# A change to a kernel

A Trainium2 kernel in raw Bass. Each change is traced through the code before it is run; then its result is given, and at the end why.

## The inputs

The reference program's inputs, by name, type and shape:

~~~text
x: float32 [8, 256, 256]
ctx_1024: float32 [8, 256, 256]
g_xattn: float32 [2]
g_ffn: float32 [2]
L0_ffn_gate_w: float32 [32, 256]
L0_ffn_gate_bias: float32 [32]
L0_ffn_w_gate: float32 [32, 128, 256]
L0_ffn_w_up: float32 [32, 128, 256]
L0_ffn_w_down: float32 [32, 256, 128]
L0_ffn_sh_gate: float32 [256, 256]
L0_ffn_sh_up: float32 [256, 256]
L0_ffn_sh_down: float32 [256, 256]
L1_xattn_Wq: float32 [256, 256]
L1_xattn_bq: float32 [256]
L1_xattn_Wk: float32 [256, 256]
L1_xattn_bk: float32 [256]
L1_xattn_Wv: float32 [256, 256]
L1_xattn_bv: float32 [256]
L1_xattn_Wo: float32 [256, 256]
L1_xattn_bo: float32 [256]
L1_ffn_gate_w: float32 [2, 256]
L1_ffn_w1: float32 [2, 256, 1024]
L1_ffn_b1: float32 [2, 1024]
L1_ffn_w2: float32 [2, 1024, 256]
L1_ffn_b2: float32 [2, 256]
L1_ffn_sw1: float32 [256, 1024]
L1_ffn_sb1: float32 [1024]
L1_ffn_sw2: float32 [1024, 256]
L1_ffn_sb2: float32 [256]
~~~

## The kernel

This version passes the check below. Parts that the changes do not touch are left out, as marked.

~~~python
from contextlib import ExitStack
import concourse.bass as bass
from concourse import mybir
F32 = mybir.dt.float32
F16 = mybir.dt.float16
BF16 = mybir.dt.bfloat16
I32 = mybir.dt.int32
ALU = mybir.AluOpType
ACT = mybir.ActivationFunctionType
AX = mybir.AxisListType
ds = bass.ds
P = 128
B, S, D = 8, 256, 256
TOK = B * S
NT = TOK // P
KC = D // P
CH = 512
NC = TOK // CH
CT = CH // P
E, INNER, GROUPS, TOP_GROUPS, TOP_K = 32, 128, 8, 4, 8
PER_GROUP = E // GROUPS
SHARED = 2
NE = E + SHARED
EW = 3 * D
HEADS, DH, WINDOW = 16, 16, 64
# ... lines 26 to 28 left out
UB = HIDDEN // P
SU = 2 * P
STEPS2 = TOK // SU + 1
# ... lines 32 to 45 left out
TILES = TOK * TOP_K // P + E
TPAIRS = TILES // 2
BODY = 4
BODIES = TPAIRS // BODY
EPAD = 6
RAWS = 5
# ... lines 52 to 63 left out
        self.engine, self.sem, self.at = engine, sem, 0
    def inc(self, ins):
        ins.then_inc(self.sem, 1)
        self.at = self.at + 1
        return ins
    def wait(self):
        self.engine.wait_ge(self.sem, self.at)
def since(engine, sem, count):
    if not isinstance(count, int) or count > 0:
        engine.wait_ge(sem, count)
def flat(t):
    return t[:, :, :].rearrange("p a n -> p (a n)")
def one(a):
    return a.rearrange("p a n -> p (a n)")
def two_layers(nc, x, ctx_in, ctxT_in, wexp, wrest, rows_in, cols_in, out):
    st = ExitStack()
    with st:
        def sb(name, shape, dt=F32):
            return st.enter_context(nc.sbuf_tensor(name, shape, dt))
        def sem(name):
            return st.enter_context(nc.semaphore(name))
# ... lines 85 to 91 stand in the diff
        rows = sb("rows", [P, ROWS])
        cols = sb("cols", [P, COLS])
        tg = sb("tg", [P, 4])
        tgw = sb("tgw", [P, 4])
        ident = sb("ident", [P, D])
# ... lines 97 to 105 left out
        tB = sb("tB", [P, NT])
# ... lines 107 to 109 left out
        HT = sb("HT", [P, 2 * KC * TOK], F16)
# ... lines 111 to 126 left out
        H_hi = sb("H_hi", [P, 4, CH], F16)
        H_lo = sb("H_lo", [P, 4, CH], F16)
        identh = sb("identh", [P, P], F16)
        toks = sb("toks", [P, NT])
# ... lines 131 to 137 stand in the diff
        slot4 = sb("slot4", [P, 4])
        waiter = sb("waiter", [P, 1])
# ... lines 140 to 142 left out
        qa = sb("qa", [P, 3, 4 * S], F16)
# ... lines 144 to 155 left out
        score, sc, w8, lg = (router[:, n * 512:n * 512 + 512] for n in range(4))
        g_room = router[:, 2048:3072].rearrange("p (a n) -> p a n", a=8)
# ... lines 158 to 163 left out
        slots = lg
        tiles_i, tiles_f, tiles_sum, first_slot = (
            sc[:, 0:32].bitcast(I32), sc[:, 32:64], sc[:, 64:96], sc[:, 96:128])
        over, ecol, all_one = (router[:, 3968:4032].rearrange("p (g e) -> p g e", g=2), router[:, 4032:4034],
# ... lines 168 to 170 left out
        H16 = big[:, 2 * E * EW - 16384:2 * E * EW - 8192].rearrange("p (c n) -> p c n", c=NT)
        wide = one(headsel[:, :, :]).bitcast(F16)
        tile_no, before, ones16 = wide[:, 0:8 * TILES], wide[:, 8 * TILES:8 * TILES + P], \
# ... lines 174 to 199 left out
        H2 = big[:, 2 * REST:2 * REST + 2 * KC * TOK].rearrange("p (q h n) -> p q h n", q=B, h=2)
        G2 = [t.rearrange("p (h n) -> p h n", h=2) for t in [qa[:, n, :] for n in range(3)] + [ew_raw[:, 0, 0:CH].bitcast(F16)]]
        X2 = one(sT_hi).bitcast(F32).rearrange("p (q h n) -> p q h n", q=4, h=2)
# ... lines 203 to 209 stand in the diff
        rows_st = flat(H_hi)[:, 1024:2048].bitcast(F32).rearrange("p (h d) -> p h d", h=2)
        gT = flat(stage).bitcast(F16).rearrange("p (q n) -> p q n", q=2)
        raw = [ew_raw[:, 0, :], ew_raw[:, 1, :], pc_raw[:, 0:EW]] + \
            [one(qa[:, :, :]).bitcast(F32)[:, n * EW:n * EW + EW] for n in range(2)]
        piece_room = ([pc_raw[:, :], one(ew_raw[:, :, :])[:, 0:PW]] * 2
                      + [one(ew_raw[:, :, :])[:, 0:PW]] + [flat(TM)[:, n * PW:n * PW + PW] for n in range(3)]
# ... lines 216 to 230 left out
        def both_spans(t):
            first = spans(t)
# ... lines 233 to 252 left out
        ps = st.enter_context(nc.psum_tensor("ps", [P, 8, 512], F32))
        ps16 = [ps[:, n, :].bitcast(F16) for n in range(8)]
# ... lines 255 to 274 left out
        raw_loaded = [sem(f"raw_loaded{n}") for n in range(RAWS)]
        raw_hi_done = sem("raw_hi_done")
        raw_split = [sem(f"raw_split{n}") for n in range(RAWS)]
        pc_loaded = [sem(f"pc_loaded{n}") for n in range(6)]
        pc_hi_done, pc_split = sem("pc_hi_done"), sem("pc_split")
        rows_hi_done, rows_lo_done, h_stored = sem("rows_hi_done"), sem("rows_lo_done"), sem("h_stored")
        mask_done, ranked = sem("mask_done"), sem("ranked")
        ecol_ready, erow_turned, offs_ready = sem("ecol_ready"), sem("erow_turned"), sem("offs_ready")
        list_ready, ones_used = sem("list_ready"), sem("ones_used")
# ... lines 284 to 286 left out
        g_turned, gt_done, h_turned, ht_done = sem("g_turned"), sem("gt_done"), sem("h_turned"), sem("ht_done")
# ... lines 288 to 294 stand in the diff
        down_done, added = sem("down_done"), sem("added")
# ... lines 296 to 311 left out
        r2_hi_done, r2_lo_done, x3_stored = sem("r2_hi_done"), sem("r2_lo_done"), sem("x3_stored")
# ... lines 313 to 319 stand in the diff
        EVICT_AT = {8: 6, 9: 7}
# ... lines 321 to 360 left out
        def within(b):
            return not isinstance(b, int) or b < B
        block = st.enter_context(nc.Block())
        @block.sync
        def _(sp):
            sp.dma_start(rows[:, :], rows_in.broadcast_to([P, ROWS])).then_inc(rows_loaded, 16)
            for q in range(4):
                sp.dma_start(TM[:, 4 * q:4 * q + 4, :], ctx_in[:, 4 * q:4 * q + 4, :]).then_inc(ctx_loaded[q], 16)
                sp.dma_start(X[:, 4 * q:4 * q + 4, :], x[:, 4 * q:4 * q + 4, :]).then_inc(x_in[q], 16)
            sp.dma_start(cols[:, :], cols_in).then_inc(cols_loaded, 16)
            for m in range(RAWS):
# ... lines 372 to 384 stand in the diff
                    .then_inc(pc_loaded[room_sem(n)], 16)
            def store_y(s, q):
                sp.wait_ge(y_done, s + 1)
                sp.dma_start(y_rows[ds(s * 2 * P, 2 * P), :].rearrange("(j p) n -> p j n", j=2),
                             Y[:, q, :].rearrange("p (j n) -> p j n", j=2)).then_inc(y_stored[q], 16)
            for n in range(RAWS):
                sp.wait_ge(raw_split[n], (NE - 1 - n) // RAWS + 1)
            load_piece(0, 0)
# ... lines 393 to 399 stand in the diff
                    store_y(i * BODY + q, q)
# ... lines 401 to 403 left out
            sp.wait_ge(ctx_split, 2)
# ... lines 405 to 408 left out
            def store_rows2(n):
                sp.wait_ge(r2_lo_done, n + 1)
                sp.dma_start(h2_rows.rearrange("(p t) n -> p t n", t=NT)[:, 2 * n:2 * n + 2, :],
                             H2[:, n, :, :]).then_inc(h_stored, 16)
            for n in range(B):
                if n == B - 2:
                    sp.wait_ge(y_added, 1)
                    sp.dma_start(x3_rows[:, 0:CT, :], X[:, 0:CT, :]).then_inc(x3_stored, 16)
                store_rows2(n)
            for c in range(1, NC):
                sp.wait_ge(y_added, c + 1)
                sp.dma_start(x3_rows[:, CT * c:CT * c + CT, :], X[:, CT * c:CT * c + CT, :]).then_inc(x3_stored, 16)
        @block.gpsimd
        def _(pool):
# ... lines 423 to 425 left out
            nc.gpsimd.affine_select(out=ident[:, 0:P], in_=ident[:, 0:P], pattern=[[-1, P]], base=0,
                                    channel_multiplier=1, compare_op=ALU.not_equal, fill=1.0).then_inc(ident_ready, 1)
            nc.gpsimd.memset(halfs[:, :], -0.5)
            pool.wait_ge(ident_ready, 1)
            nc.gpsimd.tensor_copy(identb[:, :], ident[:, 0:P]).then_inc(consts_ready, 1)
# ... lines 431 to 436 left out
            for qt in range(2):
                v = maskb[:, qt, :].rearrange("p (h q) -> p h q", h=2)
                step.inc(nc.gpsimd.affine_select(out=v, in_=v, pattern=[[0, 2], [-1, SPAN]],
                                                 base=WINDOW * (1 + qt), channel_multiplier=1,
                                                 compare_op=ALU.is_ge, fill=NEG))
                step.wait()
                step.inc(nc.gpsimd.affine_select(out=v, in_=v, pattern=[[0, 2], [1, SPAN]],
                                                 base=WINDOW * (1 - qt), channel_multiplier=-1,
                                                 compare_op=ALU.is_ge, fill=NEG))
            step.wait()
            step.inc(nc.gpsimd.affine_select(out=slot4[:, :], in_=slot4[:, :], pattern=[[-32, 4]], base=-16,
                                             channel_multiplier=1, compare_op=ALU.is_ge, fill=0.0))
            step.wait()
            nc.gpsimd.affine_select(out=slot4[:, :], in_=slot4[:, :], pattern=[[32, 4]], base=31,
                                    channel_multiplier=-1, compare_op=ALU.is_ge, fill=0.0).then_inc(consts_ready, 1)
# ... lines 452 to 463 left out
            def head_selector():
                step.inc(nc.gpsimd.memset(nm_sel, 0.0))
                step.wait()
                for row in range(0, P, GRP):
                    if row % 32 < 2 * GRP:
                        step.inc(nc.gpsimd.affine_select(out=nm_sel, in_=nm_sel, pattern=[[-1, GRP], [0, P]], base=-row,
                                                         channel_multiplier=1, compare_op=ALU.not_equal, fill=1.0))
                        step.wait()
            def rows_lo(n):
                pool.wait_ge(rows_hi_done, n + 1)
                nc.gpsimd.tensor_tensor(H16[:, 2 * n:2 * n + 2, D:2 * D], R[:, 2 * n:2 * n + 2, :],
                                        H16[:, 2 * n:2 * n + 2, 0:D], ALU.subtract).then_inc(rows_lo_done, 1)
            def set_lo(m):
                hi, lo = set_home(m)
                pool.wait_ge(raw_hi_done, m + 1)
                nc.gpsimd.tensor_tensor(lo, raw[m % RAWS], hi, ALU.subtract).then_inc(raw_split[m % RAWS], 1)
# ... lines 480 to 483 left out
            def list_constants():
# ... lines 485 to 490 stand in the diff
                nc.gpsimd.iota(tile_no, pattern=[[8, TILES // 8], [0, TOP_K], [1, 8]], base=0, channel_multiplier=0,
                               allow_small_or_imprecise_dtypes=True)
# ... lines 493 to 495 left out
                nc.gpsimd.tensor_copy(identh[:, :], ident[:, 0:P])
                step.inc(nc.gpsimd.affine_select(out=before, in_=before, pattern=[[1, P]], base=0,
                                                 channel_multiplier=-1, compare_op=ALU.is_gt, fill=0.0))
# ... lines 499 to 506 left out
            pool.wait_ge(h_stored, 64)
# ... lines 508 to 514 left out
                set_lo(m)
            pool.wait_ge(list_ready, 1)
# ... lines 517 to 546 stand in the diff
            def values_lo(b, par):
                pool.wait_ge(v_hi_done, b + 1)
                nc.gpsimd.tensor_tensor(V2[par][:, :, HV:HV + DH], vt.rearrange("p (n d) -> p n d", d=DH),
                                        V2[par][:, :, 0:DH], ALU.subtract).then_inc(v_ready, 1)
            def add_bias(b):
                pool.wait_ge(turns[1].rows_ready, b + 1)
                xb = X[:, 2 * b:2 * b + 2, :]
                nc.gpsimd.tensor_tensor(xb, xb, tgb[:, 0, :].unsqueeze(1).broadcast_to([P, 2, D]), ALU.add)\
                    .then_inc(bias_added, 1)
            def rows2_lo(n):
                pool.wait_ge(r2_hi_done, n + 1)
                t, at = rows_home(n)
# ... lines 559 to 570 stand in the diff
                if b == B - 2:
                    inverse_root(5 + B, 0, FIRST_TILES)
                if b == B - 1:
# ... lines 574 to 596 stand in the diff
                pool.wait_ge(ctx_split, 2)
                pool.wait_ge(pc_split, PIECES)
                step.inc(nc.gpsimd.memset(before2, 1.0))
                step.inc(nc.gpsimd.memset(ones2, 1.0))
                step.inc(nc.gpsimd.iota(lane2, pattern=[[1, P]], base=0, channel_multiplier=0,
                                        allow_small_or_imprecise_dtypes=True))
# ... lines 603 to 606 left out
                step.inc(nc.gpsimd.affine_select(out=before2, in_=before2, pattern=[[1, P]], base=0,
                                                 channel_multiplier=-1, compare_op=ALU.is_gt, fill=0.0))
# ... lines 609 to 628 left out
            def fetch_rows(s):
                if s >= 4:
                    pool.wait_ge(turns[2].turned, B + s - 3)
                for h in range(2):
                    nc.gpsimd.indirect_dma_start(
                        out=G2[s % 4][:, h, :], out_offset=None, in_=h2_rows,
                        in_offset=bass.IndirectOffsetOnAxis(ap=list2[:, 2 * s + h:2 * s + h + 1], axis=0))\
                        .then_inc(g_loaded[s % 4], 16)
            x3_flat = x3_rows.rearrange("p t d -> (p t) d")
# ... lines 638 to 644 stand in the diff
                        in_offset=bass.IndirectOffsetOnAxis(ap=list2[:, 2 * s + h:2 * s + h + 1], axis=0))\
                        .then_inc(z_moved[s % 4], 16)
            def store_x(s):
                pool.wait_ge(y_added, NC + s + 1)
                for h in range(2):
                    nc.gpsimd.indirect_dma_start(
                        out=out_flat if s else x3_flat,
                        out_offset=bass.IndirectOffsetOnAxis(ap=list2[:, 2 * s + h:2 * s + h + 1], axis=0),
                        in_=X2[:, s % 4, h, :], in_offset=None).then_inc(z_moved[s % 4], 16)
            pool.wait_ge(route_step, LIST_OUT)
            pool.wait_ge(h_stored, ROWS_BASE + 16 * B)
            for s in range(4):
                fetch_rows(s)
            pool.wait_ge(x3_stored, 16 * NC)
# ... lines 659 to 665 stand in the diff
                if s + 4 < STEPS2:
                    fetch_rows(s + 4)
                store_x(s)
# ... lines 669 to 675 stand in the diff
            nc.scalar.activation(tg[:, :], rows[:, R_G:R_G + 4], ACT.Tanh).then_inc(tanh_ready, 1)
# ... lines 677 to 681 left out
            nc.scalar.activation(gw_hi[:, :], cols[:, C_GW:C_GW + KC * E], ACT.Copy, scale=WS).then_inc(gw_split, 1)
            def set_hi(m):
                r = raw[m % RAWS]
                act.wait_ge(raw_loaded[m % RAWS], 16 * (m // RAWS) + 16)
# ... lines 686 to 755 left out
            def tile_turned(s, q):
                act.wait_ge(g_turned, s + 1)
                since(act, gu_done, s - 1)
                nc.scalar.activation(gT[:, q % 2, :], ps16[q % 2], ACT.Copy).then_inc(gt_done, 1)
# ... lines 760 to 770 left out
            def tile_step(i, q):
                s = i * BODY + q
                tile_turned(s, q)
                if later(i) or q >= 1:
                    tile_silu(s - 1, q - 1)
                    tile_hidden_hi(s - 1, q - 1)
# ... lines 777 to 803 left out
            def key(b, half):
                act.wait_ge(k_done, 2 * b + half + 1)
# ... lines 806 to 920 left out
        def _(dve):
# ... lines 922 to 1025 left out
            def set_lo(m):
                hi, lo = set_home(m)
                dve.wait_ge(raw_hi_done, m + 1)
                nc.vector.scalar_tensor_tensor(lo, raw[m % RAWS], WS, hi, ALU.mult, ALU.subtract)\
                    .then_inc(raw_split[m % RAWS], 1)
# ... lines 1031 to 1102 left out
            def expert_mask():
                nc.vector.tensor_scalar(chosen, w8, 0.1 * NEG, None, ALU.is_lt).then_inc(mask_done, 1)
                step.inc(nc.vector.scalar_tensor_tensor(w8, w8, 0.1 * NEG, score, ALU.is_lt, ALU.mult))
                step.wait()
                step.inc(nc.vector.tensor_reduce(tA[:, :], w8.rearrange("p (t e) -> p t e", e=E), AX.X, ALU.add))
                step.wait()
                step.inc(nc.vector.tensor_scalar(tA[:, :], tA[:, :], 1e-20, None, ALU.add))
                step.wait()
                step.inc(nc.vector.reciprocal(tB[:, :], tA[:, :]))
# ... lines 1112 to 1117 stand in the diff
                dve.wait_ge(consts_ready, LISTS)
                step.inc(nc.vector.tensor_scalar(tiles_i, ps[:, 2, 0:E], P - 1.0, None, ALU.add))
# ... lines 1120 to 1130 left out
                by_tile = slots.rearrange("p (t e) -> p t e", e=E)
                step.inc(nc.vector.tensor_tensor(by_tile, ps[:, 0, :].rearrange("p (t e) -> p t e", e=E),
                                                 first_slot.unsqueeze(1).broadcast_to([P, NT, E]), ALU.add))
                for g in range(2):
                    step.inc(nc.vector.tensor_scalar(over[:, g, :], tiles_sum, row_no[:, g:g + 1], None, ALU.is_le))
                step.wait()
# ... lines 1137 to 1143 stand in the diff
                step.wait()
                step.inc(nc.vector.tensor_scalar(slot_of[:, :], flat(tops), 1.0, None, ALU.subtract))
                step.wait()
                step.inc(nc.vector.tensor_scalar(a_i, slot_of[:, :], 7, None, ALU.arith_shift_right))
                step.inc(nc.vector.tensor_scalar(b_i, slot_of[:, :], P - 1, None, ALU.bitwise_and))
# ... lines 1149 to 1154 left out
            def token_list():
                for t in range(NT):
                    w = slice(t * TOP_K * 8, (t + 1) * TOP_K * 8)
                    since(dve, ones_used, t - 1)
                    nc.vector.tensor_tensor(one_b[t % 2].rearrange("p c k j -> p c (k j)"),
                                            lane_no.rearrange("p (c n) -> p c n", c=P // 8),
                                            at_pos[:, w].unsqueeze(1).broadcast_to([P, P // 8, TOP_K * 8]),
                                            ALU.is_equal).then_inc(one_b_ready, 1)
                    nc.vector.tensor_tensor(one_a[t % 2].rearrange("p c k j -> p c (k j)"),
                                            tile_no.rearrange("p (c n) -> p c n", c=TILES // 8),
                                            at_tile[:, w].unsqueeze(1).broadcast_to([P, TILES // 8, TOP_K * 8]),
# ... lines 1166 to 1183 stand in the diff
                    xt = X[:, c * CT + t, :]
                    last = nc.vector.scalar_tensor_tensor(
                        xt, ps[:, 4 + 2 * (c % 2) + t // 2, (t % 2) * D:(t % 2) * D + D], tgw[:, 2:3], xt,
                        ALU.mult, ALU.add)
                last.then_inc(added, 1)
# ... lines 1189 to 1212 left out
            def more_constants():
                step.inc(nc.vector.tensor_tensor(gd[:, :], cols[:, C_GD + 1:C_GD + 4:2], cols[:, C_GD:C_GD + 3:2],
                                                 ALU.subtract))
                step.wait()
                step.inc(nc.vector.tensor_scalar(gd[:, :], gd[:, :], WS, None, ALU.mult))
                step.wait()
                step.inc(nc.vector.tensor_copy(gd_hi[:, :], gd[:, :]))
                step.inc(nc.vector.tensor_scalar(floor[:, :], cols[:, C_B1 + UB:C_B1 + 3 * UB], 0.0, None, ALU.max))
                step.wait()
                nc.vector.tensor_tensor(gd_lo[:, :], gd[:, :], gd_hi[:, :], ALU.subtract).then_inc(gd_ready, 1)
                step.inc(nc.vector.tensor_copy(floor_hi[:, :], floor[:, :]))
                step.wait()
                nc.vector.tensor_tensor(floor_lo[:, :], floor[:, :], floor_hi[:, :], ALU.subtract)\
                    .then_inc(gd_ready, 1)
                nc.vector.tensor_scalar(bq4[:, :], cols[:, C_BQ:C_BQ + 4], 0.25, None, ALU.mult)
                nc.vector.tensor_copy(bkc[:, :], cols[:, C_BK:C_BK + 4])
                nc.vector.tensor_scalar(tgb[:, 0, :], rows[:, R_BO:R_BO + D], tg[:, 1:2], None, ALU.mult)
                step.inc(nc.vector.tensor_tensor(tgb[:, 1, :], rows[:, R_B2:R_B2 + D], rows[:, R_B2 + D:R_B2 + 2 * D],
                                                 ALU.add))
                step.wait()
                step.inc(nc.vector.tensor_tensor(tgb[:, 1, :], tgb[:, 1, :], rows[:, R_B2 + 2 * D:R_B2 + 3 * D], ALU.add))
                step.wait()
                nc.vector.tensor_scalar(tgb[:, 1, :], tgb[:, 1, :], tg[:, 3:4], None, ALU.mult).then_inc(bias_rows, 1)
                dve.wait_ge(consts_ready, SLOT4)
                nc.vector.tensor_reduce(slotm[:, :], slot4[:, :], AX.X, ALU.add, negate=True)
# ... lines 1238 to 1250 left out
            def tile_hidden_turned(s, q):
# ... lines 1252 to 1261 stand in the diff
                    tile_gated(s - 1, q - 1)
                if later(i) or q >= 3:
                    tile_out(s - 3, q - 3, i if q >= 3 else i - 1)
                if later(i) or q >= 2:
# ... lines 1266 to 1285 stand in the diff
            piece_lo(0)
            piece_lo(1)
            for n in range(2):
                dve.wait_ge(ctx_hi_done, n + 1)
                w = slice(n * TOK, n * TOK + TOK)
# ... lines 1291 to 1307 left out
            def values_out(b):
                dve.wait_ge(v_done, b + 1)
                since(dve, v_ready, b)
                nc.vector.scalar_tensor_tensor(
                    vt.rearrange("p (k n) -> p k n", k=2), ps[:, value_bank(b), :].rearrange("p (k n) -> p k n", k=2), 1.0 / WS,
                    rows[:, R_BV:R_BV + D].unsqueeze(1).broadcast_to([P, 2, D]), ALU.mult, ALU.add).then_inc(v_out, 1)
            def maxima(b, n):
# ... lines 1315 to 1318 left out
                nc.vector.tensor_reduce(o, ps[:, a:a + 2, 0:2 * SPAN].rearrange("p a (g q) -> p a g q", g=2),
                                        AX.X, ALU.max, negate=True).then_inc(max_done, 1)
# ... lines 1321 to 1334 left out
            def half_context(b, half):
                dve.wait_ge(av_done, 8 * b + 4 * half + 4)
# ... lines 1337 to 1341 left out
                dve.wait_ge(av_read, 2 * b + half + 1)
# ... lines 1343 to 1360 left out
                                        ALU.subtract).then_inc(nm_hi_done, 1)
# ... lines 1362 to 1378 stand in the diff
                moments(2 * b, 2 * b + 2)
            def query_shift(b):
                dve.wait_ge(rstd_ready, 5 + b)
                w = ds(2 * b, 2)
# ... lines 1383 to 1388 left out
            def attend(b, par):
                for n in range(8):
                    if within(b + 1):
                        maxima(b + 1, n)
                    if n == 7 and within(b + 1):
# ... lines 1394 to 1396 left out
                    if n >= 2:
# ... lines 1398 to 1405 stand in the diff
                        values_out(b + 1)
                    if n == 4 and within(b + 2):
# ... lines 1408 to 1432 left out
                if within(b + 2):
                    split_queries(b + 2, par)
                half_context(b, 1)
            def floor_row():
                dve.wait_ge(floor_done, 1)
# ... lines 1438 to 1456 stand in the diff
                    piece_lo(8 + n)
# ... lines 1458 to 1473 left out
            def add_shared2(c):
                dve.wait_ge(d_done, UB * c + UB)
                dve.wait_ge(bias2_added, c + 1)
                for t in range(CT):
                    xt = X[:, CT * c + t, :]
# ... lines 1479 to 1525 left out
            def slots2_parts():
# ... lines 1527 to 1539 left out
                nc.vector.tensor_scalar(offs2, choice[0:1, :], float(ECOLS), None, ALU.mult).then_inc(route_step, 1)
                step.wait()
            def hot_rows(a, z):
                for t in range(a, z):
                    nc.vector.tensor_scalar(token_hot[:, t, :], lane2, pos2_f[:, t:t + 1], tok2[:, t:t + 1],
                                            ALU.is_equal, ALU.mult).then_inc(route_step, 1)
# ... lines 1546 to 1561 left out
            def list_out():
                dve.wait_ge(gate_step, LISTED)
                nc.vector.tensor_copy(list2, ps[:, 2, 4 * NT:4 * NT + 2 * STEPS2]).then_inc(route_step, 1)
# ... lines 1565 to 1578 left out
            def turn2_lo(k):
                dve.wait_ge(turns[2].turned, B + k + 1)
                since(dve, h_done, FIRST + UB * (k - 1))
                nc.vector.tensor_copy(gT2[:, k % 2, KC:2 * KC, :], ps[:, 2, :].rearrange("p (k n) -> p k n", k=KC))\
# ... lines 1583 to 1589 stand in the diff
            for n in range(LAST):
# ... lines 1591 to 1633 left out
        def _(pe):
# ... lines 1635 to 1663 left out
            def gate_up(u):
                c, s = unit(u)
                c = slice(c * CH, c * CH + CH)
                pe.wait_ge(raw_split[s], 1)
# ... lines 1668 to 1714 left out
            for t in range(NT - 1):
                rest = NT - 1 - t
                last = nc.tensor.matmul(ps[:, 0, (t + 1) * E:NT * E].rearrange("p (t e) -> p t e", e=E), ones16,
                                        chosen[:, t * E:t * E + E].unsqueeze(1).broadcast_to([P, rest, E]),
                                        start=False, stop=(t == NT - 2), skip_group_check=True)
# ... lines 1720 to 1727 stand in the diff
                for k in range(TOP_K):
                    last = nc.tensor.matmul(ps[:, 1, 0:TILES].rearrange("p (c j) -> p c j", j=8),
                                            token_b[t % 2][:, k, :], one_a[t % 2][:, :, k, :],
                                            start=(t + k == 0), stop=(t == NT - 1 and k == TOP_K - 1))
# ... lines 1732 to 1735 left out
            def tile_turn(s, q):
                pe.wait_ge(g_loaded[q], 32 * ((s - q) // BODY) + 32 if isinstance(s, int) else 8 * (s - q) + 32)
                since(pe, gt_done, s - 1)
                for part in range(2):
# ... lines 1740 to 1747 stand in the diff
                since(pe, tprod_done, s - 1)
                for j in range(2):
                    o = ps[:, 2 + q % 2, j * 2 * P:j * 2 * P + 2 * P].rearrange("p (w n) -> p w n", w=2)
                    for k in range(KC):
                        w_hi, w_lo = (t[:, 0:(E - 1) * EW + 2 * D][:, ds(at[j], 2 * D)]
# ... lines 1753 to 1792 left out
            for n in range(RAWS):
                pe.wait_ge(raw_split[n], (NE - 1 - n) // RAWS + 1)
            pe.wait_ge(added, NC)
# ... lines 1796 to 1824 left out
            def project_keys(b, half):
                if b >= 2:
                    pe.wait_ge(tq_done, b)
                    pe.wait_ge(tk_done, 2 * b + half)
                project_half(A_K, half, key_banks(b)[half], lambda k: uT_hi[:, k, ds(b * S, S)],
                             lambda k: uT_lo[:, k, ds(b * S, S)]).then_inc(k_done, 1)
# ... lines 1831 to 1950 left out
            def turn2(k):
                pe.wait_ge(g_loaded[k % 4], G_BASE + 32 * (k // 4) + 32)
# ... lines 1953 to 1955 left out
                for part in range(2):
                    for kk in range(KC):
                        for h in range(2):
                            at = kk * SU + h * P
                            src = part * D + kk * P
# ... lines 1961 to 1968 left out
            def block_at(n, at, hi_lo, k, width):
                u = n % UB
                first = (UB + u) * 2 * D + k * P
# ... lines 1972 to 1990 left out
            def second(n, at):
                pe.wait_ge(h_split, n + 1)
                u = n % UB
                if n < FIRST:
# ... lines 1995 to 2003 left out
                    tiles, bank, w_hi, w_lo = CT, 4 + 2 * (c % 2), wr_hi[:, w], wr_lo[:, w]
                else:
                    k = (n - FIRST) // UB
                    if u == 0:
                        pe.wait_ge(y_added, NC + max(k - 1, 0))
# ... lines 2009 to 2172 left out
~~~

## The check

Each version is built for the chip and then run in the instruction-level simulator with its race detector on. The run must end, and the outputs must be finite and agree with the reference within bounds. A version can fail by a data race, a semaphore race, a deadlock, NaN or inf, wrong values, a read of memory that it has not written, or a refusal by the build. The simulator fills memory that was never written with NaN and refuses most reads of bytes that still belong to an earlier tile.

## Change 1, to the kernel above

~~~diff
--- before.py
+++ after.py
@@ -85,7 +85,8 @@
         UNITS = 2 * NC
         h2_rows = nc.dram_tensor("h2_rows", [TOK, 2 * D], F16, kind="Internal").ap()
         x3_rows = nc.dram_tensor("x3_rows", [P, NT, D], F32, kind="Internal").ap()
-        h_rows = nc.dram_tensor("h_rows", [TOK, 2 * D], F16, kind="Internal").ap()
+        HROW = 2 * D + 2 * E
+        h_rows = nc.dram_tensor("h_rows", [TOK, HROW], F16, kind="Internal").ap()
         y_rows = nc.dram_tensor("y_rows", [TILES * P, D], F32, kind="Internal").ap()
         X = sb("X", [P, NT, D])
         TM = sb("TM", [P, NT, D])
@@ -131,7 +132,9 @@
         toks_i = sb("toks_i", [P, NT], I32)
         row_no = sb("row_no", [P, 2])
         slot_of = sb("slot_of", [P, NT * TOP_K], I32)
-        weight_of = sb("weight_of", [P, NT, TOP_K])
+        tile_e = sb("tile_e", [P, TILES])
+        expert_no = sb("expert_no", [P, E])
+        slot_w = sb("slot_w", [P, 2 * BODY])
         tops = sb("tops", [P, NT, TOP_K])
         maskb = sb("maskb", [P, 2, 2 * SPAN], BF16)
         headsel = sb("headsel", [P, HEADS, P], BF16)
@@ -203,7 +206,9 @@
         gT2 = one(sT_lo)[:, 0:2048].rearrange("p (q a n) -> p q a n", q=2, a=2 * KC)
         lists = one(decs[:, :, :]).bitcast(I32)
         token_of, offs = lists[:, 0:TILES], lists[0:1, 256:256 + EPAD + TILES + 2]
-        G = HT[:, 0:BODY * 4 * D].rearrange("p (q n) -> p q n", q=BODY)
+        G = [HT[:, n * 2 * HROW:(n + 1) * 2 * HROW] for n in range(3)] + [flat(qa)[:, 0:2 * HROW]]
+        masked_w = flat(tops)
+        e_wide = g_room[:, 2, :].bitcast(F16).rearrange("p (g n) -> p g n", g=2)
         Y = HT[:, BODY * 4 * D:BODY * 8 * D].bitcast(F32).rearrange("p (q n) -> p q n", q=BODY)
         Z = HT[:, :].bitcast(F32).rearrange("p (n d) -> p n d", d=D)
         aT = act_s[:, :, :].bitcast(F16).rearrange("p a (s k n) -> p a s k n", s=2, k=KC)
@@ -288,7 +293,7 @@
         gu_done, tsilu_done, tprod_done = sem("gu_done"), sem("tsilu_done"), sem("tprod_done")
         th_hi_done, th_lo_done = sem("th_hi_done"), sem("th_lo_done")
         dn_done, y_done = sem("dn_done"), sem("y_done")
-        weights_ready = sem("weights_ready")
+        weights_ready, w_stored, w_taken = sem("weights_ready"), sem("w_stored"), sem("w_taken")
         z_moved, z_added = [sem(f"z_moved{n}") for n in range(4)], sem("z_added")
         gate_up_done, silu_done, prod_done = sem("gate_up_done"), sem("silu_done"), sem("prod_done")
         H_hi_done, H_lo_done = sem("H_hi_done"), sem("H_lo_done")
@@ -313,7 +318,10 @@
         GATED, RANKED, LISTED = 1, 2, 3
         SECOND, OFFS, HOT = 1, 2, NT + 3
         BIASES, LIST_OUT = HOT + 1, HOT + 2
-        G_BASE, IN_BASE, ROWS_BASE = 32 * BODIES, 64 * B, 64
+        G_BASE, ROWS_BASE = 32 * BODIES, 64
+        def landed(t):
+            return 64 + 128 * (t // 4 - (0 if t % 4 >= 2 else 1))
+        IN_BASE = [landed(NT - 4 + n) + 128 for n in range(4)]
         GATES_AFTER, FIRST_UNITS = (3, 5), (5, 7)
         ROWS_AT = {6: 6, 7: 7}
         TURN_AT = {6: 7, 7: 8}
@@ -372,13 +380,17 @@
                 sp.dma_start(raw[m], wexp[m, :, :]).then_inc(raw_loaded[m], 16)
             def store_rows(q):
                 sp.wait_ge(rows_lo_done, 2 * q + 2)
-                sp.dma_start(h_rows[4 * P * q:4 * P * q + 4 * P, :].rearrange("(c p) n -> p c n", c=4),
+                sp.dma_start(h_rows[4 * P * q:4 * P * q + 4 * P, 0:2 * D].rearrange("(c p) n -> p c n", c=4),
                              H16[:, 4 * q:4 * q + 4, :]).then_inc(h_stored, 16)
             for m in range(RAWS, NE):
                 sp.wait_ge(raw_split[m % RAWS], m // RAWS)
                 sp.dma_start(raw[m % RAWS], wexp[m, :, :]).then_inc(raw_loaded[m % RAWS], 16)
                 if m in (6, 8, 10, 12):
                     store_rows((m - 6) // 2)
+                if m == 22:
+                    sp.wait_ge(weights_ready, 1)
+                    sp.dma_start(h_rows[:, 2 * D:HROW].rearrange("(c p) n -> p c n", c=NT),
+                                 w8.bitcast(F16).rearrange("p (c n) -> p c n", c=NT)).then_inc(w_stored, 16)
             def load_piece(n, split):
                 since(sp, pc_split, split)
                 sp.dma_start(piece_room[n], wrest[:, PIECE_ORDER[n] * PW:PIECE_ORDER[n] * PW + PW])\
@@ -393,7 +405,8 @@
             load_piece(1, 0)
             for s in range(3 * BODY):
                 store_y(s, s % BODY)
-            sp.wait_ge(weights_ready, 1)
+            sp.wait_ge(list_ready, 1)
+            sp.wait_ge(w_stored, 16)
             sp.dma_start(ctx_raw, ctxT_in).then_inc(ctxT_loaded, 16)
             with sp.Fori(3, BODIES) as i:
                 for q in range(BODY):
@@ -485,6 +498,8 @@
                 pool.wait_ge(scan_done, B)
                 nc.gpsimd.iota(toks_i[:, :], pattern=[[P, NT]], base=0, channel_multiplier=1)
                 nc.gpsimd.memset(offs, 0)
+                nc.gpsimd.iota(expert_no[:, :], pattern=[[EW, E]], base=0, channel_multiplier=0,
+                               allow_small_or_imprecise_dtypes=True)
                 nc.gpsimd.memset(ones16, 1.0)
                 nc.gpsimd.iota(lane_no, pattern=[[8, P // 8], [0, TOP_K], [1, 8]], base=0, channel_multiplier=0,
                                allow_small_or_imprecise_dtypes=True)
@@ -517,30 +532,42 @@
             pool.wait_ge(h_stored, 64)
             pool.wait_ge(gate_up_done, UNITS)
             pool.wait_ge(logits_done, 1)
+            pool.wait_ge(w_stored, 16)
             for s in range(TPAIRS):
+                if s == 3:
+                    pool.wait_ge(raw_split[3], (NE - 4) // RAWS + 1)
+                    pool.wait_ge(raw_split[4], (NE - 5) // RAWS + 1)
                 if s >= BODY:
                     pool.wait_ge(g_turned, s - BODY + 1)
+                    pool.wait_ge(w_taken, s - BODY + 1)
                 for j in range(2):
                     a = 2 * s + j
                     nc.gpsimd.indirect_dma_start(
-                        out=G[:, s % BODY, 2 * D * j:2 * D * j + 2 * D], out_offset=None, in_=h_rows,
+                        out=G[s % BODY][:, HROW * j:HROW * j + HROW], out_offset=None, in_=h_rows,
                         in_offset=bass.IndirectOffsetOnAxis(ap=token_of[:, a:a + 1], axis=0))\
                         .then_inc(g_loaded[s % BODY], 16)
                 if s == TPAIRS // 2:
                     head_selector()
-            def fetch(b, g):
-                if b:
-                    pool.wait_ge(z_added, 16 * (b - 1) + 4 * g + 4)
-                t = 2 * b + g // 2
+            def fetch(g):
+                t = g // 2
                 for k in range(4 * (g % 2), 4 * (g % 2) + 4):
                     nc.gpsimd.indirect_dma_start(
-                        out=Z[:, (g // 2) * TOP_K + k, :], out_offset=None, in_=y_rows,
+                        out=Z[:, t * TOP_K + k, :], out_offset=None, in_=y_rows,
                         in_offset=bass.IndirectOffsetOnAxis(ap=slot_of[:, t * TOP_K + k:t * TOP_K + k + 1], axis=0))\
                         .then_inc(z_moved[g], 16)
+            def add_fetched(tiles, first, last):
+                for k in range(first, last):
+                    for t in tiles:
+                        pool.wait_ge(z_moved[t % 4], landed(t) + 16 * k)
+                        nc.gpsimd.indirect_dma_start(
+                            out=X[:, t, :], out_offset=None, in_=y_rows,
+                            in_offset=bass.IndirectOffsetOnAxis(ap=slot_of[:, t * TOP_K + k:t * TOP_K + k + 1], axis=0),
+                            compute_op=ALU.add).then_inc(z_moved[t % 4], 16)
             for q in range(BODY):
                 pool.wait_ge(y_stored[q], 16 * BODIES)
             for g in range(4):
-                fetch(0, g)
+                fetch(g)
+            pool.wait_ge(added, NC)
             def keys_lo(b):
                 pool.wait_ge(kh_done, b + 1)
                 nc.gpsimd.tensor_tensor(kl[b % 3], tk, kh[b % 3], ALU.subtract).then_inc(k_ready, 1)
@@ -559,12 +586,13 @@
                 nc.gpsimd.tensor_tensor(H2[:, n, :, D:2 * D], t[:, 2 * at:2 * at + 2, :],
                                         H2[:, n, :, 0:D], ALU.subtract).then_inc(r2_lo_done, 1)
             def attend(b, par):
-                if b + 3 < B:
-                    fetch(b + 3, 0)
-                    fetch(b + 3, 1)
+                fours = range(8 + 4 * (b // 2), 12 + 4 * (b // 2))
+                half = 4 * (b % 2)
+                if b < 4:
+                    add_fetched(fours, half, half + 2)
                 add_bias(b)
-                if b + 3 < B:
-                    fetch(b + 3, 2)
+                if b < 4:
+                    add_fetched(fours, half + 2, half + 3)
                 if b + 2 < B:
                     inverse_root(7 + b, 2 * b + 4, 2 * b + 6)
                     keys_lo(b + 2)
@@ -574,23 +602,21 @@
                     inverse_root(6 + B, FIRST_TILES, FFN_EARLY)
                 if b + 1 < B:
                     values_lo(b + 1, 1 - par)
-                if b + 3 < B:
-                    fetch(b + 3, 3)
+                if b < 4:
+                    add_fetched(fours, half + 3, half + 4)
                 if b >= B - 2:
                     for n in range(3):
                         rows2_lo(3 * (b - B + 2) + n)
-            fetch(1, 0)
+            add_fetched((2, 3), 0, 2)
             inverse_root(5, 0, 2)
-            for g in range(1, 4):
-                fetch(1, g)
+            add_fetched((2, 3), 2, TOP_K)
             keys_lo(0)
             values_lo(0, 0)
-            fetch(2, 0)
-            fetch(2, 1)
+            add_fetched(range(4, 8), 0, 3)
             inverse_root(6, 2, 4)
-            fetch(2, 2)
-            fetch(2, 3)
+            add_fetched(range(4, 8), 3, 6)
             keys_lo(1)
+            add_fetched(range(4, 8), 6, TOP_K)
             for b in range(B):
                 attend(b, b % 2)
             def routing_constants():
@@ -638,7 +664,7 @@
             out_flat = out.rearrange("p t d -> (p t) d")
             def fetch_x(s):
                 if s >= 4:
-                    pool.wait_ge(z_moved[s % 4], IN_BASE + 64 * (s // 4))
+                    pool.wait_ge(z_moved[s % 4], IN_BASE[s % 4] + 64 * (s // 4))
                 for h in range(2):
                     nc.gpsimd.indirect_dma_start(
                         out=X2[:, s % 4, h, :], out_offset=None, in_=x3_flat,
@@ -659,7 +685,7 @@
             fetch_x(0)
             fetch_rows(4)
             store_x(0)
-            pool.wait_ge(z_moved[0], IN_BASE + 64)
+            pool.wait_ge(z_moved[0], IN_BASE[0] + 64)
             for s in range(1, 4):
                 fetch_x(s)
             for s in range(1, STEPS2):
@@ -669,7 +695,7 @@
                 if s + 3 < STEPS2:
                     fetch_x(s + 3)
             for n in range(4):
-                pool.wait_ge(z_moved[n], IN_BASE + 64 * ((STEPS2 - 1 - n) // 4 + 1))
+                pool.wait_ge(z_moved[n], IN_BASE[n] + 64 * ((STEPS2 - 1 - n) // 4 + 1))
         @block.scalar
         def _(act):
             act.wait_ge(rows_loaded, 16)
@@ -1112,6 +1138,9 @@
                 step.wait()
                 step.inc(nc.vector.tensor_scalar(tB[:, :], tB[:, :], tgw[:, 2:3], SCALE, ALU.mult, ALU.mult))
                 step.wait()
+                w_of = w8.rearrange("p (t e) -> p t e", e=E)
+                nc.vector.tensor_tensor(w_of, w_of, tB[:, :].unsqueeze(2).broadcast_to([P, NT, E]), ALU.mult)\
+                    .then_inc(weights_ready, 1)
             def slot_numbers():
                 step.inc(nc.vector.memset(all_one, 1.0))
                 dve.wait_ge(ranked, 1)
@@ -1137,7 +1166,9 @@
                 step.inc(nc.vector.tensor_tensor(slots, slots, chosen, ALU.mult))
                 step.inc(nc.vector.tensor_reduce(ecol, over, AX.X, ALU.add))
                 step.wait()
-                nc.vector.tensor_scalar(ecol, ecol, E - 1.0, float(EW), ALU.min, ALU.mult).then_inc(ecol_ready, 1)
+                step.inc(nc.vector.tensor_scalar(ecol, ecol, E - 1.0, float(EW), ALU.min, ALU.mult))
+                step.wait()
+                nc.vector.tensor_copy(e_wide, ecol.unsqueeze(2).broadcast_to([P, 2, P])).then_inc(ecol_ready, 1)
                 for t in range(NT):
                     last = nc.vector.max(tops[:, t, :], slots[:, t * E:t * E + E])
                 step.inc(last)
@@ -1166,18 +1197,10 @@
                                             ALU.is_equal).then_inc(one_a_ready, 1)
                 dve.wait_ge(erow_turned, 1)
                 nc.vector.tensor_copy(offs[:, EPAD:EPAD + TILES], ps[0:1, 3, 0:TILES]).then_inc(offs_ready, 1)
+                step.inc(nc.vector.tensor_copy(tile_e[:, :], ps[:, 3, 0:TILES]))
+                step.wait()
                 dve.wait_ge(ones_used, NT)
                 nc.vector.tensor_copy(token_of, ps[:, 1, 0:TILES]).then_inc(list_ready, 1)
-            def slot_weight(k):
-                by_tile = slots.rearrange("p (t e) -> p t e", e=E)
-                of_tile = sc.rearrange("p (t e) -> p t e", e=E)
-                step.inc(nc.vector.tensor_tensor(of_tile, by_tile, tops[:, :, k:k + 1].broadcast_to([P, NT, E]),
-                                                 ALU.is_equal))
-                step.wait()
-                step.inc(nc.vector.tensor_tensor(sc, sc, w8, ALU.mult))
-                step.wait()
-                step.inc(nc.vector.tensor_reduce(weight_of[:, :, k], of_tile, AX.X, ALU.add))
-                step.wait()
             def add_shared(c):
                 dve.wait_ge(down_done, c + 1)
                 for t in range(CT):
@@ -1252,10 +1275,25 @@
                 dve.wait_ge(h_turned, s + 1)
                 since(dve, dn_done, s - 1)
                 nc.vector.tensor_copy(HTt[q % 2], ps16[6 + q % 2][:, 0:4 * P]).then_inc(ht_done, 1)
+            def tile_weights(s):
+                of_row = G[s % BODY].bitcast(F32).rearrange("p (j n) -> p j n", j=2)
+                since(dve, y_done, s - BODY + 1)
+                since(dve, w_taken, s - 1)
+                for j in range(2):
+                    at = 2 * (s % BODY) + j
+                    last = nc.vector.scalar_tensor_tensor(
+                        masked_w[:, (at % 4) * E:(at % 4) * E + E], expert_no[:, :], tile_e[:, 2 * s + j:2 * s + j + 1],
+                        of_row[:, j, D:D + E], ALU.is_equal, ALU.mult, accum_out=slot_w[:, at:at + 1])
+                last.then_inc(w_taken, 1)
             def tile_out(s, q, uses):
                 dve.wait_ge(dn_done, s + 1)
+                dve.wait_ge(w_taken, s + 1)
                 since(dve, y_stored[q % BODY], 16 * uses)
-                nc.vector.tensor_copy(Y[:, q % BODY, :], ps[:, 4 + q % 2, :]).then_inc(y_done, 1)
+                for j in range(2):
+                    at = 2 * (q % BODY) + j
+                    last = nc.vector.tensor_scalar(Y[:, q % BODY, j * D:j * D + D], ps[:, 4 + q % 2, j * D:j * D + D],
+                                                   slot_w[:, at:at + 1], None, ALU.mult)
+                last.then_inc(y_done, 1)
             def tile_step(i, q):
                 s = i * BODY + q
                 if later(i) or q >= 1:
@@ -1266,20 +1304,17 @@
                     tile_hidden_turned(s - 2, q - 2)
                 if later(i) or q >= 1:
                     tile_hidden_lo(s - 1, q - 1)
-            for n in range(TOP_K):
-                tile_step(n // BODY, n % BODY)
-                slot_weight(n)
-            nc.vector.tensor_tensor(weight_of[:, :, :], weight_of[:, :, :],
-                                    tB[:, :].unsqueeze(2).broadcast_to([P, NT, TOP_K]), ALU.mult)\
-                .then_inc(weights_ready, 1)
-            more_constants()
-            with dve.Fori(TOP_K // BODY, BODIES) as i:
+                    tile_weights(s - 1)
+            for i in range(BODIES):
                 for q in range(BODY):
                     tile_step(i, q)
+                if i == 1:
+                    more_constants()
             tile_gated(TPAIRS - 1, BODY - 1)
             tile_out(TPAIRS - 3, BODY - 3, BODIES - 1)
             tile_hidden_turned(TPAIRS - 2, BODY - 2)
             tile_hidden_lo(TPAIRS - 1, BODY - 1)
+            tile_weights(TPAIRS - 1)
             tile_out(TPAIRS - 2, BODY - 2, BODIES - 1)
             tile_hidden_turned(TPAIRS - 1, BODY - 1)
             tile_out(TPAIRS - 1, BODY - 1, BODIES - 1)
@@ -1362,17 +1397,18 @@
             def turn_maxima(b):
                 dve.wait_ge(nm_turned, b + 1)
                 nc.vector.tensor_copy(nmT[:, :], ps[:, maxima_bank(b), 0:2 * P]).then_inc(nm_ready, 1)
-            def add_rows(b, g):
-                t = ds(2 * b + g // 2, 1)
-                dve.wait_ge(z_moved[g], 64 * b + 64)
+            def add_rows(g):
+                t = g // 2
+                dve.wait_ge(z_moved[g], 64)
                 for k in range(4 * (g % 2), 4 * (g % 2) + 4):
-                    done = 16 * b + (g // 2) * TOP_K + k
-                    since(dve, z_added, done)
-                    xt = one(X[:, t, :])
-                    nc.vector.scalar_tensor_tensor(xt, Z[:, (g // 2) * TOP_K + k, :], weight_of[:, t, k], xt,
-                                                   ALU.mult, ALU.add).then_inc(z_added, 1)
+                    since(dve, z_added, t * TOP_K + k)
+                    nc.vector.tensor_tensor(X[:, t, :], X[:, t, :], Z[:, t * TOP_K + k, :], ALU.add).then_inc(z_added, 1)
             def query_moments(b):
-                dve.wait_ge(z_added, 16 * b + 16)
+                if b:
+                    for t in (2 * b, 2 * b + 1):
+                        dve.wait_ge(z_moved[t % 4], landed(t) + 16 * TOP_K)
+                else:
+                    dve.wait_ge(z_added, 16)
                 tile_stats(2 * b)
                 step.inc(tile_stats(2 * b + 1))
                 step.wait()
@@ -1398,8 +1434,6 @@
                         probabilities_lo(b, n - 2)
                     if n == 2 and later(b):
                         context_lo(b - 1)
-                    if n < 4 and within(b + 2):
-                        add_rows(b + 2, n)
                     if n == 6 and b == 0:
                         floor_row()
                     if n == 3 and within(b + 1):
@@ -1438,19 +1472,15 @@
                 nc.vector.scalar_tensor_tensor(tgb[:, 1, :], ps[:, 4, 0:D], tgw[:, 3:4], tgb[:, 1, :],
                                                ALU.mult, ALU.add).then_inc(floor_added, 1)
             for g in range(4):
-                add_rows(0, g)
+                add_rows(g)
                 piece_lo(4 + g)
             query_moments(0)
             values_out(0)
             query_shift(0)
-            add_rows(1, 0)
             query_turn_lo(0, 0)
-            add_rows(1, 1)
             split_queries(0, 0)
             for n in range(8):
                 maxima(0, n)
-                if n < 2:
-                    add_rows(1, 2 + n)
                 if n == 2:
                     query_moments(1)
                 if n < 4:
@@ -1583,7 +1613,7 @@
                     .then_inc(turns[2].lo_done, 1)
             def add_routed(k):
                 dve.wait_ge(d_done, FIRST + UB * k + UB)
-                dve.wait_ge(z_moved[k % 4], IN_BASE + 64 * (k // 4) + 32)
+                dve.wait_ge(z_moved[k % 4], IN_BASE[k % 4] + 64 * (k // 4) + 32)
                 xk = one(X2[:, k % 4, :, :])
                 nc.vector.scalar_tensor_tensor(xk, ps[:, 4 + k % 2, :], tgw[:, 3:4], xk, ALU.mult, ALU.add)\
                     .then_inc(y_added, 1)
@@ -1720,8 +1750,8 @@
             last.then_inc(ranked, 1)
             pe.wait_ge(ecol_ready, 1)
             pe.wait_ge(prod_done, UNITS)
-            nc.tensor.transpose(ps[0:1, 3, 0:P], ecol[:, 0:1], ident[:, 0:P])
-            nc.tensor.transpose(ps[0:1, 3, P:2 * P], ecol[:, 1:2], ident[:, 0:P]).then_inc(erow_turned, 1)
+            nc.tensor.matmul(ps[:, 3, 0:P], e_wide[:, 0, :], identh[:, :], start=True, stop=True)
+            nc.tensor.matmul(ps[:, 3, P:2 * P], e_wide[:, 1, :], identh[:, :], start=True, stop=True).then_inc(erow_turned, 1)
             for t in range(NT):
                 pe.wait_ge(one_b_scaled, t + 1)
                 pe.wait_ge(one_a_ready, t + 1)
@@ -1740,8 +1770,8 @@
                     for k in range(KC):
                         for j in range(2):
                             at = (part * KC + k) * 2 * P + j * P
-                            src = j * 2 * D + part * D + k * P
-                            last = nc.tensor.transpose(ps16[q % 2][:, at:at + P], G[:, q, src:src + P], identh[:, :])
+                            src = j * HROW + part * D + k * P
+                            last = nc.tensor.transpose(ps16[q % 2][:, at:at + P], G[q][:, src:src + P], identh[:, :])
                 last.then_inc(g_turned, 1)
             def tile_gate_up(s, q, at):
                 pe.wait_ge(gt_done, s + 1)
~~~

### Trace

1. The hunks in order.
 - `h_rows` widens from 512 to HROW = 576 fp16 columns.
 - `weight_of` (512 B) goes; `tile_e`, `expert_no`, `slot_w` come.
 - `G` becomes four buffers (three in HT, one in `qa`); `masked_w` aliases `tops`; `e_wide` aliases `g_room[:, 2]`.
 - Semaphores `w_stored` and `w_taken` are added. `IN_BASE` becomes a list.
 - SP stores weights at m == 22; the `ctx_raw` load waits on `list_ready` and `w_stored`.
 - Pool: `expert_no` iota, new gather waits, accumulating gathers into X.
 - DVE: weights multiplied in w8, `e_wide`, `tile_e`, `tile_weights`, scaled `tile_out`, unrolled loop, shorter `add_rows`.
 - PE: two matmuls replace two transposes; tile turn reads `G[q]`.

2. Space. TILES = 2048*8/128 + 32 = 160. `tile_e` takes 640 B, `expert_no` 128 B, `slot_w` 32 B; `weight_of` returns 512 B. Growth is 288 B per partition, which is small. The total cannot be formed.

3. G against Y. HT is 2*2*2048 = 8192 fp16. G[0..2] cover 0:3456. Y starts at 4*4*256 = 4096, and 3456 < 4096. G[3] is `flat(qa)[:, 0:1152]`, in a 3072-element tile. `raw[3]` is qa as fp32 0:768, fp16 0:1536, so of the `raw` rooms G[3] overlaps raw[3] alone. At s == 3 Pool waits `raw_split[3] >= (34-4)//5+1 = 7`. Sets 3, 8, ..., 33 number seven, so every use has been split. Does the split semaphore also cover the hi read? `set_lo` waits `raw_hi_done` first, and the lo reads raw itself. `raw_split[4]` gives (34-5)//5+1 = 6: sets 4 to 29. That closes G[3].

4. Does the Pool wait at s == 3 hang? Both splits come from Pool's or DVE's `set_lo`, and Pool's calls precede. DVE's splits must not need a gather beyond the third. `set_lo(m)` needs the SP loads; SP at m = 22 waits `weights_ready`, incremented at the end of DVE `expert_mask`. The question is whether DVE reaches it without raw sets > 22. The mask needs only router logits and scores, and DVE sets fed before it depend on left-out placement. Pool's `list_ready` wait follows its `set_lo` calls already, and shared experts precede `gate_up_done`. A cycle would need work on a set m > 22, such as DVE's `set_lo(m)`, before `expert_mask`; the deciding lines are left out.

5. Weight row content. w8 after `expert_mask` is masked score, then multiplied in place by tB, [P,16,32] fp32. `step.wait()` precedes. `w8.bitcast(F16)` is 1024 wide, 64 per tile: HROW - 512 = 64 matches. Destination `(c p) n -> p c n` with c = 16 puts token c*128+p, the layout used by `store_rows`. Row reading: fp32 view of G half has 288 columns per j; D:D+E = 256:288. fp16 512:576 agrees. Is w8 overwritten before the store completes? `ctx_raw` now waits `w_stored`; whether other writers touch w8 turns on hidden lines, though the old code read w8 during the first eight tile steps, so its life was longer there.

6. Gather source order. Pool waits `h_stored >= 64` and `w_stored >= 16`, full counts; the Trainium skill's DMA page says the full increment means the data has landed. DMA writes by SP in disjoint columns do not conflict.

7. `e_wide`. `g_room[:, 2, :]`: g_room is 1024 wide in 8 parts of 128 fp32, so part 2 as fp16 is 256, as [2,128]. ecol is min(...,31)*768, maximum 23808. In fp16 is that exact? 768*e = 3*256*e; 3e <= 93 fits 11 bits; 23808 < 65504. Matmul: lhsT [P,128] column-constant, so out[m,n] = sum_p ecol[p]*I[p,n] = ecol[n] on all 128 partitions. It fits bank 3. `identh` must be ready: it is written in `list_constants` on Pool by `tensor_copy`; PE formerly used `ident`. The wait on `ecol_ready` comes after DVE's `dve.wait_ge(consts_ready, LISTS)` in `slot_numbers`. The name LISTS indicates the list constants, which include `identh` and `before`; the increments are left out, but `slot_numbers` uses `row_no` from there.

8. Bank 3 columns: only 0:160 are read. Two start=True matmuls to one bank: the second clears bits, not data, and neither accumulates. `tile_e` copy reads bank 3 after `erow_turned`; formerly only `offs` did. PE's `tile_gate_up` writes bank 2 + q%2 = 3 at s = 1. What orders the `tile_e` read before it? `list_ready` follows in DVE with `step.wait()` before it; Pool gathers wait `list_ready`, and PE turns wait `g_loaded`. Closed, with transitive semaphores.

9. `e_wide` aliasing: g_room part 2 must be dead after group routing, and step order on DVE precedes. Could `over`, at router 3968, overlap? g_room spans 2048:3072, part 2 is 2304:2432. No overlap by these numbers; the names between are left out.

10. `expert_no` is iota with step 768, `tile_e` has 768*e. Equality is exact in fp32. Pad slots carry whatever token the list holds; their weight is multiplied but the y row is never fetched. `masked_w` aliases `tops`: 16*8 = 128 fp32, four E-wide slots; at%4. `tops` is last read by `slot_of`, earlier on DVE with waits; the old `slot_weight` that read it is gone.

11. `tile_weights(s)`: needs G loaded; it follows `tile_hidden_lo(s)` on DVE, whose data derives from PE's `tile_turn(s)`, which waited `g_loaded`. The slot_w WAR: `since(y_done, s-3)` covers tile s-4. `w_taken >= s-1` covers s-2's masked slot; at%4 for s and s-2 match. For s the two j are adjacent and disjoint. Same-instruction accum_out in fp32 is legal. Pool reuse of G waits `g_turned` and `w_taken` >= s-3, i.e. tile s-4 consumed.

12. `tile_out` waits `w_taken >= s+1`. tile_step at q calls tile_out(s-3) before tile_weights(s-1); tile_weights(s-3) was two steps earlier. Tail: weights(79), out(77..79) are satisfied. `uses` for static i = 0, q = 3: `16*0` skipped by `since`; the unrolled form gives ints. `later(i)` with int 0 must be false; TOP_K's static steps passed ints before.

13. SP deadlock: `store_y` for 12 tiles, then `list_ready`, all earlier. Does `ctx_raw` alias something formerly guarded by `weights_ready` at step 8, such as `tops` or slots or w8? SP reaches it after y_done 12, past the slot reads. `masked_w` is in its own tile.

14. X accumulation. `fetch(g)` adds tiles 0,1 on DVE: z_moved[g] = 64 each. `landed(t)`: t=2: 2%4>=2, 64+0 = 64; t=4: 4//4-1 = 0, 64; t=6: 64+128 = 192; t=8: 192; t=12: 320; t=14: 448. Sequence on z_moved[0]: 64, then tile 4 to 192, tile 8 to 320, tile 12 to 448. On z_moved[2]: tile 2 to 192, 6 to 320, 10 to 448, 14 to 576. IN_BASE[0] = landed(12)+128 = 448; IN_BASE[2] = landed(14)+128 = 576. Consistent. Each add waits landed + 16k, the previous add complete, so accumulates of one tile are serial. `compute_op` runs on Pool, which the Trainium skill's DMA page requires.

15. X writers around it: `pool.wait_ge(added, NC)` orders the shared adds. `add_bias(b)` writes X tiles 2b,2b+1 after `rows_ready b+1`, following `query_moments(b)`, which waits both tiles' 8 adds. `attend(0)` adds tiles 8..11 k 0..4, `attend(1)` k 4..8; attend(2), (3) tiles 12..15. Does `attend(b)` on Pool block? query_moments(4) needs tiles 8, 9, done after attend(1); DVE calls it in attend around b = 2 or 3. query_moments(2) needs tiles 4, 5, all issued before attend. query_moments(1) needs tiles 2, 3, and Pool's `inverse_root(5)` sits after k 0..1, needing only moments 0.

16. `query_moments(b)` in a possible DVE loop: `for t in (2*b, ...)`, `t % 4`, and `if b` demand an int b. The attend code retains `later(b)`, `within(b+1)`, and `attend` takes `par`; `w = ds(2 * b, 2)` suits either. If the DVE attends were in a Fori, `z_moved[t % 4]` would fail at build; Pool's loop is `for b in range(B)`. `if n == 6 and b == 0` and the removed `ds` in `add_rows` leave the DVE loop's form unseen.

17. Forecast. Every printed chain closes; the riskiest new access is the accumulating gather into X, closed by `pool.wait_ge(z_moved[t % 4], landed(t) + 16 * k)` and by `added` before it. Left-out lines (the SP m = 22 cycle, w8 reuse) remain as residual risk, so a pass is expected.

Verdict before the run: it passes the check (chance of passing: 66 in 100).

### Result

The version produced NaN or inf.

~~~text
NonfiniteError: TM has 493 nan elements, 0.376129150390625%
~~~

## Trying a fix

The message counts 493 NaN in `TM`; 493 is 0.376129% of 131072 = 128 * 1024, the element count of `w8.bitcast(F16)` in SP's new store at `m == 22`. `router`, which holds `w8`, is likely a view of `TM`. The weights are fp32: 128 * 16 * 8 = 16384 are nonzero, and the low halves of about 1 in 32, some 512, have the fp16 NaN pattern. So step 5 matched widths but not the meaning of the halves. The indirect gather from `h_rows` would meet the same patterns. A repair can move both row parts under one type that is finite for each. F32 serves: a finite fp16 in the high half never gives an all-ones fp32 exponent. Changing only the `w8` store would leave the gather faulty.

~~~diff
--- before.py
+++ after.py
@@ -87,5 +87,5 @@
         x3_rows = nc.dram_tensor("x3_rows", [P, NT, D], F32, kind="Internal").ap()
         HROW = 2 * D + 2 * E
-        h_rows = nc.dram_tensor("h_rows", [TOK, HROW], F16, kind="Internal").ap()
+        h_rows = nc.dram_tensor("h_rows", [TOK, HROW // 2], F32, kind="Internal").ap()
         y_rows = nc.dram_tensor("y_rows", [TILES * P, D], F32, kind="Internal").ap()
         X = sb("X", [P, NT, D])
@@ -208,4 +208,5 @@
         token_of, offs = lists[:, 0:TILES], lists[0:1, 256:256 + EPAD + TILES + 2]
         G = [HT[:, n * 2 * HROW:(n + 1) * 2 * HROW] for n in range(3)] + [flat(qa)[:, 0:2 * HROW]]
+        H32 = big[:, 2 * E * EW - 16384:2 * E * EW - 8192].bitcast(F32).rearrange("p (c n) -> p c n", c=NT)
         masked_w = flat(tops)
         e_wide = g_room[:, 2, :].bitcast(F16).rearrange("p (g n) -> p g n", g=2)
@@ -381,6 +382,6 @@
             def store_rows(q):
                 sp.wait_ge(rows_lo_done, 2 * q + 2)
-                sp.dma_start(h_rows[4 * P * q:4 * P * q + 4 * P, 0:2 * D].rearrange("(c p) n -> p c n", c=4),
-                             H16[:, 4 * q:4 * q + 4, :]).then_inc(h_stored, 16)
+                sp.dma_start(h_rows[4 * P * q:4 * P * q + 4 * P, 0:D].rearrange("(c p) n -> p c n", c=4),
+                             H32[:, 4 * q:4 * q + 4, :]).then_inc(h_stored, 16)
             for m in range(RAWS, NE):
                 sp.wait_ge(raw_split[m % RAWS], m // RAWS)
@@ -390,6 +391,6 @@
                 if m == 22:
                     sp.wait_ge(weights_ready, 1)
-                    sp.dma_start(h_rows[:, 2 * D:HROW].rearrange("(c p) n -> p c n", c=NT),
-                                 w8.bitcast(F16).rearrange("p (c n) -> p c n", c=NT)).then_inc(w_stored, 16)
+                    sp.dma_start(h_rows[:, D:D + E].rearrange("(c p) n -> p c n", c=NT),
+                                 w8.rearrange("p (c n) -> p c n", c=NT)).then_inc(w_stored, 16)
             def load_piece(n, split):
                 since(sp, pc_split, split)
@@ -544,5 +545,5 @@
                     a = 2 * s + j
                     nc.gpsimd.indirect_dma_start(
-                        out=G[s % BODY][:, HROW * j:HROW * j + HROW], out_offset=None, in_=h_rows,
+                        out=G[s % BODY][:, HROW * j:HROW * j + HROW].bitcast(F32), out_offset=None, in_=h_rows,
                         in_offset=bass.IndirectOffsetOnAxis(ap=token_of[:, a:a + 1], axis=0))\
                         .then_inc(g_loaded[s % BODY], 16)
~~~

Both stores and the gather now move F32 words, 256 + 32 = 288 per row, the same 1152 bytes as before. Fp16 pairs and weights are both finite in that type, while PE still reads only the fp16 hi and lo columns. No wait, count or SBUF size changes. The remaining risk is a second fault after this early store, such as an alias on a left-out line of the new buffers or an order of the accumulating gathers into `X`. Chance of passing: 70 in 100.

The patched version passed the check.

The run confirms that moving the rows as `F32` clears the NaN report and shows no second fault; it was not run on a chip. The same bytes travel between the same places in the same order, so the patch only quiets the check and gives up nothing. "would leave the gather faulty" is not shown: a patch of the store alone was not run, and that gather moves bytes correctly. That `router` lies in `TM` rests on a left-out line.

## Why change 1 failed

The deciding rule is read from the message's element count and from a repair that changes only dtypes and the column units that follow from them: the simulator tests a DMA operand for finiteness in the dtype of the view through which it is read. A chip would not be harmed by the F16 form. The Trainium skill's DMA page makes an ordinary copy a memcpy and, float32r destinations aside, a cast only a change of dtype. Before the change `h_rows` held only real fp16 values, and the weights stayed in SBUF as fp32.

The trace in hindsight. Step 5 stopped at size: "`w8.bitcast(F16)` is 1024 wide, 64 per tile: HROW - 512 = 64 matches." It never asked what the halves of an fp32 weight look like as fp16. Step 6 likewise checked only order, and step 5's fp32 reading of the row confirmed layout alone.

The printed code sufficed to foresee the patterns: `ALU.mult` by `tB` leaves arbitrary mantissas, and the store's operand and `h_rows` were both F16. The check names "NaN or inf" as a failure of the version; that a DMA operand on the way is tested too is shown only by the run.

Step 7's reliance on the name `LISTS` and step 15's "around b = 2 or 3" were guesses, not closures. Step 17 was wrong to call the accumulating gather into X the riskiest new access: the version failed at the weight store, and the patched version leaves that gather as it was. The counts in steps 2, 3, 11 and 14 hold on recounting.

To carry over. When a change packs fp32 words beside fp16 data and moves them by DMA under an fp16 view, ask whether any half can form an fp16 NaN or inf pattern; this simulator judges the operand by the dtype of the view through which it is read, although a same-dtype copy, unless into float32r, moves only bytes.
